# A change to a kernel

A Trainium2 kernel in Tile. Each change is traced through the code before it is run; then its result is given, and at the end why.

## The reference

~~~python
import numpy as np
import jax
import jax.numpy as jnp
def _softmax(x, axis=-1):
    return jax.nn.softmax(x, axis=axis)
def _gelu(x):
    return jax.nn.gelu(x, approximate=True)
def _silu(x):
    return jax.nn.silu(x)
def _sigmoid(x):
    return jax.nn.sigmoid(x)
def _layernorm(x, axis=-1, eps=1e-05):
    m = jnp.mean(x, axis=axis, keepdims=True)
    v = jnp.var(x, axis=axis, keepdims=True)
    return (x - m) / jnp.sqrt(v + eps)
def _scatter_add(tgt, idx, src, axis=0):
    return tgt.at[idx].add(src)
def _segment_sum(src, seg, n):
    return jax.ops.segment_sum(src, seg, n)
kernel_name = 'mk_seq_postln_d1_jaxref_r8_3449e5'
def setup_inputs(seed: int=0):
    np.random.seed(seed)
    _w = jnp.asarray
    def _L0_attn_setup():
        import jax, jax.numpy as jnp
        import numpy as np
        import math
        N_EMBD = 256
        N_HEAD = 16
        RATIO_KV = 4
        N_HEAD_KV = N_HEAD // RATIO_KV
        HEAD_DIM = N_EMBD // N_HEAD
        def alibi_slopes(n_heads):
            def pow2_slopes(n):
                start = 2 ** (-2 ** (-(math.log2(n) - 3)))
                return [start * start ** i for i in range(n)]
            if math.log2(n_heads).is_integer():
                return jnp.array(pow2_slopes(n_heads), dtype=jnp.float32)
            cp2 = 2 ** math.floor(math.log2(n_heads))
            base = pow2_slopes(cp2)
            if n_heads <= 2 * cp2:
                s = base + base[0::2]
            else:
                s = base + base[0::2] + base[1::2]
            return jnp.array(s[:n_heads], dtype=jnp.float32)
        key = jax.random.key(seed)
        ks = jax.random.split(key, 5)
        B, T = (4, 256)
        scale = 1.0 / math.sqrt(N_EMBD)
        x = jax.random.normal(ks[0], (B, T, N_EMBD), dtype=jnp.float32)
        Wq = jax.random.normal(ks[1], (N_EMBD, N_EMBD), dtype=jnp.float32) * scale
        Wk = jax.random.normal(ks[2], (N_EMBD, N_HEAD_KV * HEAD_DIM), dtype=jnp.float32) * scale
        Wv = jax.random.normal(ks[3], (N_EMBD, N_HEAD_KV * HEAD_DIM), dtype=jnp.float32) * scale
        Wo = jax.random.normal(ks[4], (N_EMBD, N_EMBD), dtype=jnp.float32) * scale
        return {'x': x, 'Wq': Wq, 'Wk': Wk, 'Wv': Wv, 'Wo': Wo}
    _L0_attn_in = _L0_attn_setup()
    def _L0_ffn_setup():
        import jax, jax.numpy as jnp
        import numpy as np
        E, H, I = (8, 256, 512)
        TOP_K = 1
        B, S = (1, 256)
        key = jax.random.key(seed)
        ks = jax.random.split(key, 7)
        std = 0.02
        return {'hidden_states': jax.random.normal(ks[0], (B, S, H), dtype=jnp.float32), 'router_w': jax.random.normal(ks[1], (E, H), dtype=jnp.float32) * std, 'gate_up_proj': jax.random.normal(ks[2], (E, H, 2 * I), dtype=jnp.float32) * std, 'down_proj': jax.random.normal(ks[3], (E, I, H), dtype=jnp.float32) * std, 'shared_gate_w': jax.random.normal(ks[4], (H, I), dtype=jnp.float32) * std, 'shared_up_w': jax.random.normal(ks[5], (H, I), dtype=jnp.float32) * std, 'shared_down_w': jax.random.normal(ks[6], (I, H), dtype=jnp.float32) * std}
    _L0_ffn_in = _L0_ffn_setup()
    _d = {'L0_attn_x': _L0_attn_in['x'], 'L0_attn_Wq': _L0_attn_in['Wq'], 'L0_attn_Wk': _L0_attn_in['Wk'], 'L0_attn_Wv': _L0_attn_in['Wv'], 'L0_attn_Wo': _L0_attn_in['Wo'], 'L0_ffn_router_w': _L0_ffn_in['router_w'], 'L0_ffn_gate_up_proj': _L0_ffn_in['gate_up_proj'], 'L0_ffn_down_proj': _L0_ffn_in['down_proj'], 'L0_ffn_shared_gate_w': _L0_ffn_in['shared_gate_w'], 'L0_ffn_shared_up_w': _L0_ffn_in['shared_up_w'], 'L0_ffn_shared_down_w': _L0_ffn_in['shared_down_w']}
    _x0 = _d['L0_attn_x']
    _d['L0_attn_x'] = jax.random.normal(jax.random.fold_in(jax.random.key(seed), 1), (2, 1024, 256), dtype=_x0.dtype)
    del _x0
    return _d
def reference(L0_attn_x, L0_attn_Wq, L0_attn_Wk, L0_attn_Wv, L0_attn_Wo, L0_ffn_router_w, L0_ffn_gate_up_proj, L0_ffn_down_proj, L0_ffn_shared_gate_w, L0_ffn_shared_up_w, L0_ffn_shared_down_w):
    def _L0_attn_ref(x, Wq, Wk, Wv, Wo):
        import jax, jax.numpy as jnp
        import numpy as np
        import math
        N_EMBD = 256
        N_HEAD = 16
        RATIO_KV = 4
        N_HEAD_KV = N_HEAD // RATIO_KV
        HEAD_DIM = N_EMBD // N_HEAD
        def alibi_slopes(n_heads):
            def pow2_slopes(n):
                start = 2 ** (-2 ** (-(math.log2(n) - 3)))
                return [start * start ** i for i in range(n)]
            if math.log2(n_heads).is_integer():
                return jnp.array(pow2_slopes(n_heads), dtype=jnp.float32)
            cp2 = 2 ** math.floor(math.log2(n_heads))
            base = pow2_slopes(cp2)
            if n_heads <= 2 * cp2:
                s = base + base[0::2]
            else:
                s = base + base[0::2] + base[1::2]
            return jnp.array(s[:n_heads], dtype=jnp.float32)
        B, T, C = x.shape
        rep = N_HEAD // N_HEAD_KV
        q = (x @ Wq).reshape(B, T, N_HEAD, HEAD_DIM).transpose(0, 2, 1, 3)
        k = (x @ Wk).reshape(B, T, N_HEAD_KV, HEAD_DIM).transpose(0, 2, 1, 3)
        v = (x @ Wv).reshape(B, T, N_HEAD_KV, HEAD_DIM).transpose(0, 2, 1, 3)
        k = jnp.repeat(k, rep, axis=1)
        v = jnp.repeat(v, rep, axis=1)
        scale = 1.0 / math.sqrt(HEAD_DIM)
        att = jnp.einsum('bhqd,bhkd->bhqk', q, k) * scale
        slopes = alibi_slopes(N_HEAD)
        pos = jnp.arange(T)
        rel = pos[None, :] - pos[:, None]
        alibi = slopes[:, None, None] * rel[None, :, :].astype(jnp.float32)
        alibi = jnp.repeat(alibi, rep, axis=0)[:N_HEAD]
        att = att + alibi[None]
        causal = jnp.triu(jnp.full((T, T), -jnp.inf, dtype=jnp.float32), k=1)
        att = att + causal[None, None]
        att = jax.nn.softmax(att.astype(jnp.float32), axis=-1).astype(q.dtype)
        y = jnp.einsum('bhqk,bhkd->bhqd', att, v)
        y = y.transpose(0, 2, 1, 3).reshape(B, T, C)
        return y @ Wo
    def _L0_ffn_ref(hidden_states, router_w, gate_up_proj, down_proj, shared_gate_w, shared_up_w, shared_down_w):
        import jax, jax.numpy as jnp
        import numpy as np
        E, H, I = (8, 256, 512)
        TOP_K = 1
        B, S = (1, 256)
        orig_shape = hidden_states.shape
        x = hidden_states.reshape(-1, H)
        T = x.shape[0]
        logits = x @ router_w.T
        top_vals, top_idx = jax.lax.top_k(logits, TOP_K)
        scores = jnp.full_like(logits, -jnp.inf)
        scores = scores.at[jnp.arange(T)[:, None], top_idx].set(top_vals)
        scores = jax.nn.sigmoid(scores.astype(jnp.float32)).astype(logits.dtype)
        xr = x[None, :, :] * scores.T[:, :, None]
        gate_up = jnp.einsum('eth,ehf->etf', xr, gate_up_proj)
        gate, up = jnp.split(gate_up, 2, axis=-1)
        routed = jnp.einsum('etf,efh->eth', up * jax.nn.silu(gate), down_proj)
        routed_sum = routed.sum(axis=0)
        shared = jax.nn.silu(x @ shared_gate_w) * (x @ shared_up_w) @ shared_down_w
        return (shared + routed_sum).reshape(orig_shape)
    x = L0_attn_x
    x = _layernorm(x + _L0_attn_ref(x, L0_attn_Wq, L0_attn_Wk, L0_attn_Wv, L0_attn_Wo), axis=-1)
    x = _layernorm(x + _L0_ffn_ref(x, L0_ffn_router_w, L0_ffn_gate_up_proj, L0_ffn_down_proj, L0_ffn_shared_gate_w, L0_ffn_shared_up_w, L0_ffn_shared_down_w), axis=-1)
    return x
_drawn_inputs = setup_inputs
def setup_inputs(seed=0):
    import zlib
    import numpy as np
    out = dict(_drawn_inputs(seed))
    spreads = {}
    factors = {'L0_ffn_router_w': 6.582,
     'L0_ffn_gate_up_proj': 6.186,
     'L0_ffn_down_proj': 6.175,
     'L0_ffn_shared_gate_w': 8.0,
     'L0_ffn_shared_up_w': 8.0,
     'L0_ffn_shared_down_w': 8.0}
    for name, (base, spread) in spreads.items():
        noise = np.random.default_rng([zlib.crc32(name.encode()), seed]).standard_normal(out[name].shape)
        drawn = base * np.exp(spread * noise) if base else spread * noise
        out[name] = jnp.asarray(drawn.astype(out[name].dtype))
    for name, factor in factors.items():
        out[name] = (out[name] * factor).astype(out[name].dtype)
    return out
~~~

## The kernel

This version passes the check below. Parts that the changes do not touch are left out, as marked.

~~~python
from contextlib import ExitStack
import concourse.bass as bass
import concourse.tile as tile
from concourse import mybir
from concourse.bass import ts
from concourse.masks import make_identity
from concourse._compat import with_exitstack
F32 = mybir.dt.float32
I32 = mybir.dt.int32
AF = mybir.ActivationFunctionType
ALU = mybir.AluOpType
AX = mybir.AxisListType
PSUM = bass.MemoryType.PSUM
P = 128
N_HEAD = 16
N_KV = 4
REP = N_HEAD // N_KV
HD = 16
PAD = 32
ROW_POS = 0
ROW_MAX = 1
ROW_HEAD = 16
EPS = 1e-5
MASKED = -3.0e38
LEAD = 10
MANUAL = {
# ... lines 27 to 31 left out
def alibi_slopes():
    start = 2.0 ** (-(2.0 ** (-(4 - 3))))
    return [start * start**i for i in range(N_KV)]
# ... lines 35 to 50 left out
):
    nc = tc.nc
    B, T, C = x.shape
    E, _, F2 = gate_up.shape
    FF = F2 // 2
    KC = C // P
    FC = FF // P
    QT = T // P
    NTT = B * QT
    TB = 512
    TPB = TB // P
    HALF = N_KV // 2
    OWN = 2
    NO = NTT - OWN
    SOON = 4
    SLOTS = (E * OWN + NO) * P
    ROW = C + 4
    NUM, WT = C, C + 1
    GROUPS = [(0, QT), (QT + TPB, TPB), (QT, TPB)]
# ... lines 70 to 72 left out
    const = ctx.enter_context(tc.tile_pool(name="const", bufs=1))
    stat = ctx.enter_context(tc.tile_pool(name="stat", bufs=4))
    attn_scope = ExitStack()
    acon = attn_scope.enter_context(tc.tile_pool(name="acon", bufs=1))
    xs = const.tile([P, NTT, ROW], F32, tag="xs", name="xs")
    wq_raw = acon.tile([P, KC, C], F32, tag="wq_raw", name="wq_raw")
    wk_raw = acon.tile([P, KC, N_KV * HD], F32, tag="wk_raw", name="wk_raw")
    wv_sb = acon.tile([P, KC, N_KV * HD], F32, tag="wv", name="wv_sb")
    wo_sb = acon.tile([P, KC, C], F32, tag="wo", name="wo_sb")
    rw_raw = acon.tile([E, C], F32, tag="rw_raw", name="rw_raw")
# ... lines 83 to 90 left out
    sh_gu = const.tile([P, KC, F2], F32, tag="sh_gu", name="sh_gu")
    sh_d = const.tile([P, FC, C], F32, tag="sh_d", name="sh_d")
# ... lines 93 to 96 left out
    for i in range(2):
        m = acon.tile([P, REP, N_KV, PAD], F32, tag=f"mneg{i}", name=f"mneg{i}")
        nc.gpsimd.memset(m, 0.0)
        mnegs.append(m)
    ident = const.tile([P, P], F32, tag="ident", name="ident")
    make_identity(nc, ident)
    neg_half = const.tile([P, 1], F32, tag="neg_half", name="neg_half")
    nc.gpsimd.memset(neg_half, -0.5)
    wq_pad = acon.tile([P, KC, REP, N_KV, PAD], F32, tag="wq_pad", name="wq_pad")
    wk_pad = acon.tile([P, KC, N_KV, PAD], F32, tag="wk_pad", name="wk_pad")
    nc.vector.memset(wk_pad, 0.0)
    nc.vector.memset(wq_pad, 0.0)
    for c in range(KC):
        nc.vector.tensor_scalar_mul(
            wq_pad[:, c, :, :, ROW_HEAD : ROW_HEAD + HD],
            wq_raw[:, c, :].rearrange("p (g r d) -> p r g d", g=N_KV, d=HD),
            scale,
        )
# ... lines 115 to 118 left out
    rowsel = acon.tile([P, 2], F32, tag="rowsel", name="rowsel")
    qbias = acon.tile([P, 1], F32, tag="qbias", name="qbias")
    slopes = acon.tile([P, N_KV], F32, tag="slopes", name="slopes")
    nc.vector.tensor_reduce(rowsel[:, 0:1], ident[:, ROW_POS::PAD], AX.X, ALU.add)
    nc.vector.tensor_reduce(rowsel[:, 1:2], ident[:, ROW_MAX::PAD], AX.X, ALU.add)
    for g, slope in enumerate(alibi_slopes()):
        nc.vector.tensor_scalar_mul(
            slopes[:, g : g + 1], ident[:, g * PAD + ROW_POS : g * PAD + ROW_POS + 1], slope
        )
    nc.vector.tensor_reduce(qbias, slopes, AX.X, ALU.add)
    kaug = acon.tile([P, T], F32, tag="kaug", name="kaug")
    nc.gpsimd.iota(
        kaug, [[1, T]], base=0, channel_multiplier=0, allow_small_or_imprecise_dtypes=True
    )
    nc.vector.tensor_scalar(kaug, kaug, rowsel[:, 0:1], rowsel[:, 1:2], ALU.mult, ALU.add)
    vs = []
    for b in range(B):
        v = acon.tile([P, QT, N_KV, PAD], F32, tag=f"v{b}", name=f"v_{b}")
        nc.gpsimd.memset(v, 0.0)
        nc.gpsimd.memset(v[:, :, :, HD : HD + 1], 1.0)
        vs.append(v)
    iota_e = const.tile([P, E], F32, tag="iota_e", name="iota_e")
    nc.gpsimd.iota(
        iota_e, [[1, E]], base=0, channel_multiplier=0, allow_small_or_imprecise_dtypes=True
    )
    ones = const.tile([P, P], F32, tag="ones", name="ones")
    nc.gpsimd.memset(ones, 1.0)
    before = const.tile([P, P], F32, tag="before", name="before")
    nc.gpsimd.affine_select(
        out=before,
        in_=ones,
        pattern=[[1, P]],
        compare_op=ALU.is_gt,
        fill=0.0,
        base=0,
        channel_multiplier=-1,
    )
    hot = const.tile([P, NTT, E], F32, tag="hot", name="hot")
    top = const.tile([P, NTT], F32, tag="top", name="top")
    first_e = const.tile([P, NTT], F32, tag="first_e", name="first_e")
    rank_f = const.tile([P, NTT], F32, tag="rank_f", name="rank_f")
    slots = const.tile([P, NTT], I32, tag="slots", name="slots")
    slots2 = const.tile([P, NTT], I32, tag="slots2", name="slots2")
    cum = const.tile([P, NTT + 1, E], F32, tag="cum", name="cum")
    nc.gpsimd.memset(cum[:, 0], 0.0)
    more_e = const.tile([P, NO], I32, tag="more_e", name="more_e")
    how_many = const.tile([P, 1], I32, tag="how_many", name="how_many")
    x1T = const.tile([P, KC, NTT * P], F32, tag="x1T", name="x1T")
    rwT = acon.tile([P, KC, E], F32, tag="rwT", name="rwT")
    logits = const.tile([P, NTT, E], F32, tag="logits", name="logits")
    slot_x = tc.dram_tile([SLOTS, ROW], F32, name="slot_x")
    z_dram = tc.dram_tile([NTT * P, C], F32, name="z_dram")
    slot_xt = slot_x.rearrange("(n p) c -> p n c", p=P)
    nc.gpsimd.iota(
        xs[:, :, NUM : NUM + 1].bitcast(I32), [[P, NTT], [0, 1]], base=0, channel_multiplier=1
    )
    nc.gpsimd.memset(xs[:, :, WT + 1 :], 0.0)
    def layernorm(t):
        st = stat.tile([P, nc.vector.BN_STATS_DIM], F32, tag="bn", name="bn")
        mv = stat.tile([P, nc.vector.BN_AGGR_DIM], F32, tag="mv", name="mv")
        rstd = stat.tile([P, 1], F32, tag="rstd", name="rstd")
        nc.vector.bn_stats(st, t)
        nc.vector.bn_aggr(mv, st)
        nc.vector.tensor_scalar_add(rstd, mv[:, 1:2], EPS)
        nc.gpsimd.tensor_tensor(rstd, rstd, neg_half, ALU.pow)
        return lambda: nc.vector.tensor_scalar(
            t, t, mv[:, 0:1], rstd, ALU.subtract, ALU.mult
        )
    def scatter(to, rows, index, last, group):
        inst = nc.gpsimd.indirect_dma_start(
            out=to,
            out_offset=bass.IndirectOffsetOnAxis(ap=index, axis=0),
            in_=rows,
            in_offset=None,
            bounds_check=last,
            oob_is_err=False,
        )
        tc.declare_no_dep(inst.ins, group=group, reason="rows differ")
        tc.add_to_no_dep_group(group, inst.ins)
    def scatter_x(tt, index):
        scatter(slot_x, xs[:, tt, :], index, SLOTS - 1, "x")
    with (
        tc.tile_pool(name="xT", bufs=1) as xTp,
        tc.tile_pool(name="qk", bufs=2) as qkp,
        tc.tile_pool(name="probT", bufs=4) as ptp,
        tc.tile_pool(name="rowmax", bufs=2) as mp,
        tc.tile_pool(name="y", bufs=2) as yp,
        tc.tile_pool(name="rt", bufs=1) as rtp,
        tc.tile_pool(name="sh", bufs=1) as shp,
        tc.tile_pool(name="ps_st", bufs=3, space=PSUM) as ps_st,
        tc.tile_pool(name="ps_y", bufs=1, space=PSUM) as ps_y,
        tc.tile_pool(name="ps_m", bufs=1, space=PSUM) as ps_m,
        tc.manual_schedule(engines=MANUAL),
    ):
        qT, kT, xT = {}, {}, {}
        empty = shp.tile([P, ROW], F32, tag="th", name="empty")
        nc.gpsimd.memset(empty, 0.0)
        nc.gpsimd.memset(empty[:, NUM : NUM + 1].bitcast(I32), NTT * P)
        nc.sync.dma_start(out=slot_xt, in_=empty.unsqueeze(1).broadcast_to([P, SLOTS // P, ROW]))
        def pj_tile(name):
            return ps_m.tile([P, 512], F32, tag="m", name=name)
        def own_tiles(b, xTb):
            xT[b] = xTb
            kT[b] = qkp.tile([P, T], F32, tag="kT", name=f"kT_{b}")
            qT[b] = qkp.tile([P, REP, T], F32, tag="qT", name=f"qT_{b}")
        def project(dst, b, w, cols):
            for c in range(KC):
                nc.tensor.matmul(
                    dst, lhsT=w(c), rhs=xT[b][:, c, cols], start=(c == 0), stop=(c == KC - 1)
                )
        def wq_of(r):
            return lambda c: wq_pad[:, c, r].rearrange("p g d -> p (g d)")
        def wk_of(c):
            return wk_pad[:, c].rearrange("p g d -> p (g d)")
        def turn_x(b, i):
            if b not in xT:
                xTb = ptp.tile([P, KC, T], F32, tag="pT", name=f"xT_{b}")
                own_tiles(b, xTb)
            tp = ps_st.tile([P, KC, 512], F32, tag="st", name="xtp")
            for c in range(KC):
                for j in range(4):
                    nc.tensor.transpose(tp[:, c, ts(j, P)], xs[:, b * QT + i + j, ts(c, P)], ident)
            nc.scalar.copy(xT[b][:, :, i * P : (i + 4) * P], tp)
        def do_kv(b, i):
            cols = slice(i * P, (i + 4) * P)
            pj = ps_st.tile([P, 2, 512], F32, tag="st", name="kvpj")
            project(pj[:, 0], b, wk_of, cols)
            nc.vector.tensor_add(kT[b][:, cols], pj[:, 0], kaug[:, cols])
            pv = pj[:, 1, : 4 * N_KV * HD].rearrange("p (j g d) -> p j g d", j=4, d=HD)
            for j in range(4):
                for c in range(KC):
                    nc.tensor.matmul(
                        pv[:, j].rearrange("p g d -> p (g d)"),
                        lhsT=xT[b][:, c, ts(i + j, P)],
                        rhs=wv_sb[:, c, :],
                        start=(c == 0),
                        stop=(c == KC - 1),
                    )
            nc.scalar.copy(vs[b][:, i : i + 4, :, 0:HD], pv)
        def do_q(b, r, i):
            cols = slice(i * P, (i + 4) * P)
            pj = ps_st.tile([P, 2, 512], F32, tag="st", name="qpj")
            for j in range(2):
                project(pj[:, j], b, wq_of(r + j), cols)
                nc.scalar.activation(qT[b][:, r + j, cols], pj[:, j], AF.Identity, bias=qbias)
        def projections():
            halves = [(b, i) for b in range(B) for i in range(0, QT, 4)][1:]
            pieces = [(4, lambda h=halves[0]: turn_x(*h))]
            for h, after in zip(halves, [*halves[1:], None]):
                pieces.append((11, lambda h=h: do_kv(*h)))
                pieces.append((14, lambda h=h: do_q(h[0], 0, h[1])))
                if after:
                    pieces.append((4, lambda h=after: turn_x(*h)))
                pieces.append((14, lambda h=h: do_q(h[0], 2, h[1])))
            return pieces
        def first_projections():
            own_tiles(0, xTp.tile([P, KC, T], F32, tag="xT", name="xT_0"))
            cols = slice(0, 512)
            warm = ps_st.tile([P, 2, 512], F32, tag="st", name="warm")
            zeros = mnegs[0].rearrange("p r g d -> p (r g d)")
            for i in range(2):
                nc.tensor.matmul(warm[:, i], lhsT=zeros[:, :P], rhs=zeros, start=True, stop=True)
            tp = ps_st.tile([P, KC, 512], F32, tag="st", name="xtp0")
            for c in range(KC):
                for j in range(4):
                    nc.tensor.transpose(tp[:, c, ts(j, P)], xs[:, j, ts(c, P)], ident)
            nc.scalar.copy(xT[0][:, 0, cols], tp[:, 0])
            nc.vector.tensor_copy(xT[0][:, 1, cols], tp[:, 1])
            do_kv(0, 0)
            for r in range(0, REP, 2):
                do_q(0, r, 0)
        def s_units(b, qt):
            units = [(0, REP, qt, 1)]
            done = 0
            while done < qt:
                n = 4 if qt - done >= 4 else 2 if qt - done >= 2 else 1
                units += [(r, 4 // n, done, n) for r in range(0, REP, 4 // n)]
                done += n
            return [(b, qt, *u) for u in units]
        rowmax, parts = {}, {}
        def start_s(unit, h):
            b, qt, r0, nr, key, n = unit
            if (b, qt) not in rowmax:
                rowmax[b, qt] = (
                    mp.tile([P, N_KV, REP, P], F32, tag="diag", name="diag"),
                    mp.tile([P, N_KV, REP, 4], F32, tag="past", name="past", bufs=6),
# ... lines 305 to 307 left out
            sp = ps_st.tile([P, HALF, 512], F32, tag="st", name="s_ps")
            mms = []
            for r in range(nr):
                for j in range(HALF):
                    rows = slice((h * HALF + j) * PAD, (h * HALF + j + 1) * PAD)
                    mms.append(
                        lambda r=r, j=j, rows=rows: nc.tensor.matmul(
                            sp[:, j, r * n * P : (r + 1) * n * P],
                            lhsT=qT[b][rows, r0 + r, ts(qt, P)],
                            rhs=kT[b][rows, key * P : (key + n) * P],
                            start=True,
                            stop=True,
                        )
                    )
            return sp, mms
        def end_s(unit, h, sp, last):
            b, qt, r0, nr, key, n = unit
            diag, past = rowmax[b, qt]
            gs = slice(h * HALF, (h + 1) * HALF)
            if key != qt:
                nc.vector.tensor_reduce(
                    past[:, gs, r0 : r0 + nr, parts[b, qt][key]],
                    sp.rearrange("p j (r k) -> p j r k", r=nr),
                    AX.X,
                    ALU.max,
                    negate=True,
                )
                return
            nc.scalar.copy(diag[:, gs].rearrange("p g r k -> p g (r k)"), sp)
            if last:
                nc.gpsimd.affine_select(
                    out=diag,
                    in_=diag,
                    pattern=[[0, REP * N_KV], [-1, P]],
                    compare_op=ALU.is_ge,
                    fill=MASKED,
                    base=0,
                    channel_multiplier=1,
                )
                for k in range(2):
                    ks = slice(k * HALF, (k + 1) * HALF)
                    at(
                        slot + 2 + k,
                        lambda ks=ks: nc.vector.tensor_reduce(
                            past[:, ks, :, 0], diag[:, ks], AX.X, ALU.max, negate=True
                        ),
                    )
        qS = {}
        def join_maxima(b, qt):
            past = rowmax.pop((b, qt))[1]
            nc.vector.tensor_reduce(
                mnegs[qt % 2][:, :, :, ROW_MAX].rearrange("p r g -> p g r"),
                past[:, :, :, : len(parts[b, qt])],
                AX.X,
                ALU.min,
            )
        def spread_maxima(b, qt):
            mT = ps_m.tile([P, REP, P], F32, tag="m", name="mT")
            for r in range(REP):
                nc.tensor.transpose(
                    mT[:, r, :], mnegs[qt % 2][:, r].rearrange("p g d -> p (g d)"), ident
                )
            q = mp.tile([P, REP, P], F32, tag="qS", name="qS")
            nc.vector.tensor_add(q, qT[b][:, :, ts(qt, P)], mT)
            qS[b, qt] = q
        probs, yTs = {}, {}
        def start_t(b, qt, kt, h):
            tp = ps_st.tile([P, HALF, 512], F32, tag="st", name="t_ps")
            mms = []
            for j in range(HALF):
                rows = slice((h * HALF + j) * PAD, (h * HALF + j + 1) * PAD)
                mms.append(
                    lambda j=j, rows=rows: nc.tensor.matmul(
                        tp[:, j, :],
                        lhsT=kT[b][rows, ts(kt, P)],
                        rhs=qS[b, qt][rows].rearrange("p r q -> p (r q)"),
                        start=True,
                        stop=True,
                    )
                )
            return tp, mms
        def end_t(b, qt, kt, h, tp):
            if (b, qt, kt) not in probs:
                if kt == qt:
                    p = ptp.tile([P, N_KV, 512], F32, tag="pD", name="pD", bufs=2)
                else:
                    p = ptp.tile([P, N_KV, 512], F32, tag="pT", name="pT")
                probs[b, qt, kt] = p
            p = probs[b, qt, kt][:, h * HALF : (h + 1) * HALF, :]
            if kt != qt:
                nc.scalar.activation(p, tp, AF.Exp)
                return
            nc.scalar.copy(p, tp)
            nc.gpsimd.affine_select(
                out=p,
                in_=p,
                pattern=[[0, HALF * REP], [1, P]],
                compare_op=ALU.is_ge,
                fill=MASKED,
                base=0,
                channel_multiplier=-1,
            )
            at(slot + 1, lambda: nc.scalar.activation(p, p, AF.Exp))
        def product(b, qt, kt, start, stop):
            p = probs.pop((b, qt, kt))
            if start:
                yTs[b, qt] = ps_y.tile([P, 512], F32, tag="y", name="yT")
            for g in range(N_KV):
                nc.tensor.matmul(
                    yTs[b, qt][g * PAD : (g + 1) * PAD],
                    lhsT=vs[b][:, kt, g, :],
                    rhs=p[:, g, :],
                    start=start,
                    stop=stop,
                )
            if stop:
                posts.append([slot + 1, finish(b, qt)])
                posts[-1].append(next(posts[-1][1]))
        def finish(b, qt):
            tt = b * QT + qt
            y_raw = yp.tile([P, REP, P], F32, tag="y_raw", name="y_raw")
            y_n = yp.tile([P, N_KV, REP, HD], F32, tag="y_n", name="y_n")
            y_nT = yp.tile([P, KC, P], F32, tag="y_nT", name="y_nT")
            nc.scalar.copy(y_raw.rearrange("p r q -> p (r q)"), yTs.pop((b, qt)))
            yield 2, 1
            yq = ps_m.tile([P, REP, N_KV, PAD], F32, tag="m", name="yq")
            for r in range(REP):
                nc.tensor.transpose(yq[:, r].rearrange("p g d -> p (g d)"), y_raw[:, r, :], ident)
            rs = stat.tile([P, REP, N_KV], F32, tag="rs", name="rs")
            nc.vector.reciprocal(rs, yq[:, :, :, HD])
            nc.vector.tensor_mul(
                y_n.rearrange("p g r d -> p r g d"),
                yq[:, :, :, 0:HD],
                rs.unsqueeze(3).broadcast_to([P, REP, N_KV, HD]),
            )
            yield 1, 1
            tp = ps_m.tile([P, KC, P], F32, tag="m", name="ytp")
            for c in range(KC):
                nc.tensor.transpose(
                    tp[:, c, :], y_n.rearrange("p g r d -> p (g r d)")[:, ts(c, P)], ident
                )
            nc.scalar.copy(y_nT, tp)
            yield 4, 1
            o_ps = ps_m.tile([P, C], F32, tag="m", name="o_ps")
            for c in range(KC):
# ... lines 453 to 457 left out
            def end_norm():
                if norm:
                    norm.pop()()
            if s_queue:
                at(slot + 2, end_norm)
                yield 1, 4
            else:
                end_norm()
                yield 1, 1
            end_norm()
            tp = ps_m.tile([P, KC, P], F32, tag="m", name="x1tp")
            for c in range(KC):
                nc.tensor.transpose(tp[:, c, :], xs[:, tt, ts(c, P)], ident)
            nc.scalar.copy(x1T[:, :, ts(tt, P)], tp)
            yield 2, 1
            lg = ps_m.tile([P, E], F32, tag="m", name="lg")
            for c in range(KC):
# ... lines 475 to 483 left out
        def route(k):
            t0, n = GROUPS[k]
            k0 = sum(g[1] for g in GROUPS[:k])
            full = [P, n, E]
            ts_ = slice(t0, t0 + n)
            hot_, top_, first_, rank_ = hot[:, ts_], top[:, ts_], first_e[:, ts_], rank_f[:, ts_]
            nc.vector.tensor_reduce(top_, logits[:, ts_], AX.X, ALU.max)
            nc.scalar.activation(xs[:, ts_, WT], top_, AF.Exp, scale=-1.0)
            nc.vector.tensor_tensor(
                hot_, logits[:, ts_], top_.unsqueeze(2).broadcast_to(full), ALU.is_equal
            )
            nc.vector.tensor_scalar_mul(hot_, hot_, -float(E))
            nc.vector.tensor_add(hot_, hot_, iota_e.unsqueeze(1).broadcast_to(full))
            nc.vector.tensor_reduce(first_, hot_, AX.X, ALU.min)
            nc.vector.tensor_tensor(
                hot_, hot_, first_.unsqueeze(2).broadcast_to(full), ALU.is_equal
            )
            for t in range(n):
                nc.vector.tensor_add(cum[:, k0 + t + 1], cum[:, k0 + t], hot[:, t0 + t])
            nc.vector.tensor_scalar_add(xs[:, ts_, WT], xs[:, ts_, WT], 1.0)
            nc.vector.reciprocal(xs[:, ts_, WT], xs[:, ts_, WT])
            yield 2, 2
            rank = ps_m.tile([P, QT, E], F32, tag="m", name="rank")[:, :n]
            rank2 = rank.rearrange("p t e -> p (t e)")
            nc.tensor.matmul(
                rank2, lhsT=before, rhs=hot_.rearrange("p t e -> p (t e)"), start=True, stop=False
            )
            nc.tensor.matmul(
# ... lines 512 to 514 left out
                start=False,
                stop=True,
            )
            place_f = rtp.tile([P, QT, E], F32, tag="place_f", name="place_f")[:, :n]
            slot_f = rtp.tile([P, QT], F32, tag="slot_f", name="slot_f")[:, :n]
            past_f = rtp.tile([P, QT], F32, tag="past_f", name="past_f")[:, :n]
            nc.vector.tensor_mul(place_f, rank, hot_)
            nc.vector.tensor_reduce(rank_, place_f, AX.X, ALU.add)
            nc.vector.tensor_scalar(
                past_f, rank_, float(OWN * P), float(SLOTS), ALU.is_ge, ALU.mult
            )
            nc.vector.tensor_scalar(first_, first_, float(E), float(OWN * P), ALU.add, ALU.mult)
# ... lines 527 to 531 left out
        def shared_pieces(tb):
            h = []
            def gate_and_up(f):
                if not h:
                    h.append(mp.tile([P, FC, TB], F32, tag="diag", name="h_sh"))
                gu = ps_st.tile([P, 2, TB], F32, tag="st", name="gu_sh")
# ... lines 538 to 547 left out
                th = shp.tile([P, TB], F32, tag="th", name="th")
# ... lines 549 to 555 left out
            def down(i):
                dp = ps_st.tile([P, 2, TB], F32, tag="st", name="dp_sh")
# ... lines 558 to 566 left out
                for j in range(2):
                    tt = tb * TPB + i + j
                    z = shp.tile([P, C], F32, tag="z", name="z_sh", bufs=2)
# ... lines 570 to 575 left out
        steps, first = [], {}
        for b, qt in order:
# ... lines 578 to 580 left out
        slot = 0
        deferred, posts, products = [], [], []
        seen, routed = set(), 0
        tail = [p for tb in (0, 1, 3) for p in shared_pieces(tb)]
        def at(when, what):
            deferred.append((when, what))
        def run(*bursts):
            bursts = [list(m) for m in bursts]
            while any(bursts):
                for m in bursts:
                    for mm in m[:HALF]:
                        mm()
                    del m[:HALF]
        def after_burst():
            for d in [d for d in deferred if d[0] <= slot]:
                deferred.remove(d)
                d[1]()
        def advance(p):
            p[2] = next(p[1], None)
            if p[2] is None:
                posts.remove(p)
            else:
                p[0] = slot + p[2][1]
        def pieces(room):
            while room > 0:
                for p in posts:
                    if p[0] <= slot and p[2][0] <= room:
                        room -= p[2][0] + 2
                        advance(p)
                        break
                else:
                    return
        def maxima():
            n = 0
            for k in order:
                if slot == 2 * first[k] - 3:
                    join_maxima(*k)
                if slot == 2 * first[k] - 2:
                    spread_maxima(*k)
                    n += 1
            return n
        def gap(room):
            nonlocal slot
            after_burst()
            if products and products[0][0] <= slot:
                product(*products.pop(0)[1])
                room -= 4
            room -= 4 * maxima()
            pieces(room)
            slot += 1
        def wide_gap(n):
            nonlocal slot, routed
            after_burst()
            if routed < len(GROUPS):
                t0, k = GROUPS[routed]
                if seen.issuperset(range(t0, t0 + k)):
                    posts.append([slot, route(routed)])
                    posts[-1].append(next(posts[-1][1]))
                    routed += 1
            if products and products[0][0] <= slot + 1:
                product(*products.pop(0)[1])
            if len(posts) > 2:
                advance(posts[0])
            maxima()
            pieces(4)
            slot += 1
            for _ in range(min(n, len(tail))):
                tail.pop(0)()
            after_burst()
            maxima()
            pieces(5)
            slot += 1
        first_projections()
        rps = ps_m.tile([P, KC, E], F32, tag="m", name="rps")
        for c in range(KC):
            nc.tensor.transpose(rps[:, c, :], rw_raw[:, ts(c, P)], ident[:E, :E])
        nc.vector.tensor_copy(rwT, rps)
        fill = projections()
        total = left = sum(p[0] for p in fill)
        slot = -LEAD
        for k in range(LEAD):
            unit = s_queue.pop(0)
            sps = [start_s(unit, h) for h in range(2)]
            run(*[m for _, m in sps])
            for h in range(2):
                end_s(unit, h, sps[h][0], h == 1)
            while fill and left * LEAD > total * (LEAD - 1 - k):
                left -= fill[0][0]
                fill.pop(0)[1]()
            gap(0)
        for n, (b, qt, kt) in enumerate(steps):
            last = n + 1 == len(steps) or steps[n + 1][:2] != (b, qt)
            made = []
            if kt != qt:
                made.append((2 * n + 2, (b, qt, kt, kt == 0, False)))
            if last:
                ready = max(2 * n + 2, 2 * first[b, qt] + 4)
                made.append((ready, (b, qt, qt, qt == 0, True)))
            if s_queue:
                unit = s_queue.pop(0)
                for h in range(2):
                    t = start_t(b, qt, kt, h)
                    s = start_s(unit, 1 - h)
                    run(t[1], s[1])
                    end_t(b, qt, kt, h, t[0])
                    end_s(unit, 1 - h, s[0], h == 1)
                    if h == 1:
                        products += made
                    gap(6)
            else:
                t = [start_t(b, qt, kt, h) for h in range(2)]
                run(t[0][1], t[1][1])
                for h in range(2):
                    end_t(b, qt, kt, h, t[h][0])
                products += made
                wide_gap(1)
# ... lines 697 to 702 left out
    with (
        tc.tile_pool(name="wgu", bufs=1) as wgup,
        tc.tile_pool(name="zt", bufs=1) as zp,
        tc.tile_pool(name="h", bufs=2) as hp,
        tc.tile_pool(name="act", bufs=2) as actp,
        tc.tile_pool(name="slot", bufs=4) as slp,
        tc.tile_pool(name="ps_gu", bufs=2, space=PSUM) as ps_gu,
        tc.tile_pool(name="ps_d", bufs=2, space=PSUM) as ps_d,
        tc.tile_pool(name="ps_t", bufs=2, space=PSUM) as ps_t,
        tc.tile_pool(name="rt2", bufs=1) as rtp,
        tc.manual_schedule(engines=MANUAL | {mybir.EngineType.SP}),
    ):
        wgu = wgup.tile([P, E, KC, F2], F32, tag="wgu", name="wgu")
        wd = wgup.tile([P, E, FC, C], F32, tag="wd", name="wd")
        def load(e):
            nc.sync.dma_start(out=wgu[:, e], in_=gate_up[e].rearrange("(c p) f -> p c f", p=P))
            nc.sync.dma_start(out=wd[:, e], in_=down[e].rearrange("(c p) n -> p c n", p=P))
        zts = []
        for i in range(4):
            z = zp.tile([P, OWN, C], F32, tag=f"zt{i}", name=f"zt{i}")
            nc.gpsimd.memset(z, 0.0)
            zts.append(z)
        def place_more():
            upto = rtp.tile([P, E, E], F32, tag="upto", name="upto")
            nc.gpsimd.memset(upto, 1.0)
            nc.gpsimd.affine_select(
                out=upto,
                in_=upto,
                pattern=[[1, E], [-1, E]],
                compare_op=ALU.is_ge,
                fill=0.0,
                base=0,
                channel_multiplier=0,
            )
            def iota(n, step, base, name):
                t = rtp.tile([P, n], F32, tag=name, name=name)
                nc.gpsimd.iota(
                    t,
                    [[step, n]],
                    base=base,
                    channel_multiplier=0,
                    allow_small_or_imprecise_dtypes=True,
                )
                return t
# ... lines 747 to 749 left out
            count = ps_t.tile([P, E], F32, tag="t", name="count")
            nc.tensor.matmul(count, lhsT=ones, rhs=cum[:, NTT], start=True, stop=True)
            n_e = rtp.tile([P, E], F32, tag="n_e", name="n_e")
            many = rtp.tile([P, E, NO], F32, tag="many", name="many")
            ends = rtp.tile([P, E], F32, tag="ends", name="ends")
            begin = rtp.tile([P, E], F32, tag="begin", name="begin")
            pairs = rtp.tile([P, E, E], F32, tag="pairs", name="pairs")
            further = rtp.tile([P, E], F32, tag="further", name="further")
            jump = rtp.tile([P, NTT], F32, tag="jump", name="jump")
            past_f = rtp.tile([P, NTT], F32, tag="past_f", name="past_f")
            place_f = rtp.tile([P, NTT, E], F32, tag="place_a", name="place_a")
# ... lines 761 to 786 left out
            past_e = rtp.tile([P, NO, E], F32, tag="many", name="past_e")
            tile_f = rtp.tile([P, NO], F32, tag="tile_f", name="tile_f")
# ... lines 789 to 799 left out
        def shared(tb):
            xin = x1T[:, :, ts(tb, TB)]
            h = hp.tile([P, FC, TB], F32, tag="h", name="h")
            for f in range(FC):
                gp = ps_gu.tile([P, TB], F32, tag="g", name="gp")
                up = ps_gu.tile([P, TB], F32, tag="u", name="up")
# ... lines 806 to 814 left out
                sg = actp.tile([P, TB], F32, tag="sg", name="sg")
# ... lines 816 to 818 left out
        def shared_down(tb, h):
            for i in range(TPB):
                dp = ps_d.tile([P, C], F32, tag="d", name="dp")
# ... lines 822 to 830 left out
                z = actp.tile([P, C], F32, tag="z", name="z")
                nc.vector.tensor_add(z, xs[:, tt, :C], dp)
                nc.sync.dma_start(out=z_dram[ts(tt, P), :], in_=z)
        def fetch(first, n):
            row = slp.tile([P, n, ROW], F32, tag="row", name="row")
            nc.sync.dma_start(out=row, in_=slot_xt[:, first : first + n])
            return row
# ... lines 838 to 851 left out
        def weigh(row, n):
            for i in range(n):
                nc.vector.tensor_scalar_mul(
                    row[:, i, :C], row[:, i, :C], row[:, i, WT : WT + 1]
                )
        def turn(row, n):
            tp = ps_t.tile([P, KC, n, P], F32, tag="t", name="xtp")
            for i in range(n):
                for c in range(KC):
                    nc.tensor.transpose(tp[:, c, i, :], row[:, i, ts(c, P)], ident)
            xT = slp.tile([P, KC, n * P], F32, tag="xT", name="slot_xT", bufs=2)
            nc.scalar.copy(xT, tp.rearrange("p c n q -> p c (n q)"))
            return xT
# ... lines 865 to 879 left out
        def gate_and_up(xT, e):
            h = hp.tile([P, FC, OWN * P], F32, tag="h", name="slot_h")
            for f in range(0, FC, 2):
                gp = ps_gu.tile([P, 2, OWN * P], F32, tag="g", name="gp")
                up = ps_gu.tile([P, 2, OWN * P], F32, tag="u", name="up")
# ... lines 885 to 895 left out
                sg = actp.tile([P, 2, OWN * P], F32, tag="sg", name="sg")
# ... lines 897 to 899 left out
        def down_and_norm(row, z, h, e):
            def dps(i):
                dp = ps_d.tile([P, C], F32, tag="d", name="dp")
                for f in range(FC):
                    nc.tensor.matmul(
                        dp,
                        lhsT=h[:, f, ts(i, P)],
                        rhs=wd[:, e, f, :],
                        start=(f == 0),
                        stop=(f == FC - 1),
                    )
                return dp
            norm_and_store(row, z, OWN, dps)
        def gate_and_up_more(xT, e):
            gp = ps_gu.tile([P, FF], F32, tag="g", name="gp")
            up = ps_gu.tile([P, FF], F32, tag="u", name="up")
# ... lines 916 to 924 left out
            sg = actp.tile([P, FF], F32, tag="sg", name="sg")
            nc.scalar.activation(sg, gp, AF.Silu)
            h = slp.tile([P, FF], F32, tag="more_h", name="more_h", bufs=2)
            nc.vector.tensor_mul(h, sg, up)
            return h
        def turn_h(h):
            tp = ps_t.tile([P, FC, P], F32, tag="t", name="htp")
            for f in range(FC):
                nc.tensor.transpose(tp[:, f, :], h[:, ts(f, P)], ident)
            hT = slp.tile([P, FC, P], F32, tag="hT", name="slot_hT", bufs=2)
            nc.scalar.copy(hT, tp)
            return hT
        def down_and_norm_more(row, z, hT, e):
            def dps(i):
                dp = ps_d.tile([P, C], F32, tag="d", name="dp")
                for f in range(FC):
                    nc.tensor.matmul(
                        dp,
                        lhsT=hT[:, f, :],
                        rhs=wd[:, bass.ds(e, 1), f, :],
                        start=(f == 0),
                        stop=(f == FC - 1),
                    )
                return dp
            norm_and_store(row, z, 1, dps)
        def expert_of(j):
            return nc.values_load(
                more_e[0:1, j : j + 1],
                engines=(mybir.EngineType.PE,),
                min_val=0,
                max_val=E - 1,
                skip_runtime_bounds_check_because="a count of at most E, bounded by E - 1",
            )
# ... lines 958 to 1021 left out
_INS = [
# ... lines 1023 to 1034 left out
_OUTS = [((2, 1024, 256), "float32")]
def kernel(**inputs):
# ... lines 1037 to 1043 left out
    for name in _INS:
        a = _np.ascontiguousarray(inputs[name])
        arrays[f"in_{name}_dram"] = a
        args.append(
            nc.dram_tensor(
# ... lines 1049 to 1051 left out
    for i, (shape, dtype) in enumerate(_OUTS):
        dt = _mybir.dt.from_np(_np.dtype(dtype))
        args.append(nc.dram_tensor(f"out_{i}_dram", shape, dt, kind="ExternalOutput").ap())
# ... lines 1055 to 1060 left out
~~~

## The check

Each version is built for the chip and then run in the instruction-level simulator with its race detector on. The run must end, and the outputs must be finite and agree with the reference within bounds. A version can fail by a data race, a semaphore race, a deadlock, NaN or inf, wrong values, a read of memory that it has not written, or a refusal by the build. The simulator fills memory that was never written with NaN and refuses most reads of bytes that still belong to an earlier tile. Tile gives a tile its slot at its first write; tiles of one tag take their slots in the order in which the code first writes them, while other ready work may be reordered; a deadlock over slots is found when the kernel is built.

## Change 1, to the kernel above

~~~diff
--- before.py
+++ after.py
@@ -131,6 +131,17 @@
         kaug, [[1, T]], base=0, channel_multiplier=0, allow_small_or_imprecise_dtypes=True
     )
     nc.vector.tensor_scalar(kaug, kaug, rowsel[:, 0:1], rowsel[:, 1:2], ALU.mult, ALU.add)
+    causal = acon.tile([P, P], F32, tag="causal", name="causal")
+    nc.gpsimd.memset(causal, -MASKED)
+    nc.gpsimd.affine_select(
+        out=causal,
+        in_=causal,
+        pattern=[[-1, P]],
+        compare_op=ALU.is_ge,
+        fill=MASKED,
+        base=0,
+        channel_multiplier=1,
+    )
     vs = []
     for b in range(B):
         v = acon.tile([P, QT, N_KV, PAD], F32, tag=f"v{b}", name=f"v_{b}")
@@ -243,7 +254,6 @@
             cols = slice(i * P, (i + 4) * P)
             pj = ps_st.tile([P, 2, 512], F32, tag="st", name="kvpj")
             project(pj[:, 0], b, wk_of, cols)
-            nc.vector.tensor_add(kT[b][:, cols], pj[:, 0], kaug[:, cols])
             pv = pj[:, 1, : 4 * N_KV * HD].rearrange("p (j g d) -> p j g d", j=4, d=HD)
             for j in range(4):
                 for c in range(KC):
@@ -254,16 +264,17 @@
                         start=(c == 0),
                         stop=(c == KC - 1),
                     )
+            nc.vector.tensor_add(kT[b][:, cols], pj[:, 0], kaug[:, cols])
             nc.scalar.copy(vs[b][:, i : i + 4, :, 0:HD], pv)
         def do_q(b, r, i):
             cols = slice(i * P, (i + 4) * P)
             pj = ps_st.tile([P, 2, 512], F32, tag="st", name="qpj")
             for j in range(2):
                 project(pj[:, j], b, wq_of(r + j), cols)
-                nc.scalar.activation(qT[b][:, r + j, cols], pj[:, j], AF.Identity, bias=qbias)
+            nc.scalar.activation(qT[b][:, r : r + 2, cols], pj, AF.Identity, bias=qbias)
+        halves = [(b, i) for b in range(B) for i in range(0, QT, 4)][1:]
         def projections():
-            halves = [(b, i) for b in range(B) for i in range(0, QT, 4)][1:]
-            pieces = [(4, lambda h=halves[0]: turn_x(*h))]
+            pieces = []
             for h, after in zip(halves, [*halves[1:], None]):
                 pieces.append((11, lambda h=h: do_kv(*h)))
                 pieces.append((14, lambda h=h: do_q(h[0], 0, h[1])))
@@ -285,8 +296,9 @@
             nc.scalar.copy(xT[0][:, 0, cols], tp[:, 0])
             nc.vector.tensor_copy(xT[0][:, 1, cols], tp[:, 1])
             do_kv(0, 0)
-            for r in range(0, REP, 2):
-                do_q(0, r, 0)
+            do_q(0, 0, 0)
+            do_q(0, 2, 0)
+            turn_x(*halves[0])
         def s_units(b, qt):
             units = [(0, REP, qt, 1)]
             done = 0
@@ -333,25 +345,30 @@
                     negate=True,
                 )
                 return
-            nc.scalar.copy(diag[:, gs].rearrange("p g r k -> p g (r k)"), sp)
-            if last:
+            if not last:
+                nc.vector.tensor_tensor(
+                    diag[:, gs].rearrange("p g r k -> p (g r) k"),
+                    sp.rearrange("p j (r k) -> p (j r) k", r=REP),
+                    causal.unsqueeze(1).broadcast_to([P, HALF * REP, P]),
+                    ALU.min,
+                )
+            else:
+                nc.scalar.copy(diag[:, gs].rearrange("p g r k -> p g (r k)"), sp)
                 nc.gpsimd.affine_select(
-                    out=diag,
-                    in_=diag,
-                    pattern=[[0, REP * N_KV], [-1, P]],
+                    out=diag[:, gs],
+                    in_=diag[:, gs],
+                    pattern=[[0, REP * HALF], [-1, P]],
                     compare_op=ALU.is_ge,
                     fill=MASKED,
                     base=0,
                     channel_multiplier=1,
                 )
-                for k in range(2):
-                    ks = slice(k * HALF, (k + 1) * HALF)
-                    at(
-                        slot + 2 + k,
-                        lambda ks=ks: nc.vector.tensor_reduce(
-                            past[:, ks, :, 0], diag[:, ks], AX.X, ALU.max, negate=True
-                        ),
-                    )
+            at(
+                slot + (1 + last if slot < 0 else 2 + 2 * last),
+                lambda: nc.vector.tensor_reduce(
+                    past[:, gs, :, 0], diag[:, gs], AX.X, ALU.max, negate=True
+                ),
+            )
         qS = {}
         def join_maxima(b, qt):
             past = rowmax.pop((b, qt))[1]
@@ -407,7 +424,10 @@
                 base=0,
                 channel_multiplier=-1,
             )
-            at(slot + 1, lambda: nc.scalar.activation(p, p, AF.Exp))
+            at(
+                slot + (3 + h if qt >= 3 else 1),
+                lambda: nc.scalar.activation(p, p, AF.Exp),
+            )
         def product(b, qt, kt, start, stop):
             p = probs.pop((b, qt, kt))
             if start:
@@ -463,7 +483,7 @@
                 yield 1, 4
             else:
                 end_norm()
-                yield 1, 1
+                yield 1, 1 + slot % 2
             end_norm()
             tp = ps_m.tile([P, KC, P], F32, tag="m", name="x1tp")
             for c in range(KC):
@@ -674,7 +694,7 @@
             if kt != qt:
                 made.append((2 * n + 2, (b, qt, kt, kt == 0, False)))
             if last:
-                ready = max(2 * n + 2, 2 * first[b, qt] + 4)
+                ready = max(2 * n + 2, 2 * first[b, qt] + (7 if qt >= 3 else 4))
                 made.append((ready, (b, qt, qt, qt == 0, True)))
             if s_queue:
                 unit = s_queue.pop(0)
~~~

### Trace

1. Hunks in order.
 - Hunk 1: new `causal` [128,128] F32 in `acon` (bufs=1), 512 bytes per partition, GpSimd memset plus select.
 - Hunks 2 and 3 (`do_kv`, `do_q`): `tensor_add` into `kT` moves below the `pv` matmuls; two ScalarE activations become one over `pj` (two banks, tag "st"); `halves` is hoisted.
 - Hunk 4: `turn_x(*halves[0])` moves from `fill` to `first_projections`.
 - Hunk 5 (`end_s`): one half of `diag` is masked by a VectorE min, the other by copy plus a half-sized select; each half reduces at its own slot.
 - Hunk 6: the diagonal Exp on tag "pD" is deferred by 3+h when qt >= 3.
 - Hunk 7: a yield in `finish` becomes `1, 1 + slot % 2`.
 - Hunk 8: `ready` uses 7 for qt >= 3.

2. `causal` is first filled with `-MASKED` = 3.0e38, finite in fp32. The select keeps it where `channel - k >= 0`, else writes -3.0e38. Min with a score therefore gives the score at keys k <= q and -3.0e38 beyond. That matches the select on the other half: pattern `[[0, REP*HALF],[-1,P]]`, 8 x 128 elements for a half of shape [128,2,4,128]. GpSimd writes all of `causal` before VectorE reads it, and Tile orders them.

3. Operands of the min: out `(g r) k` is [128,8,128]; in0 `sp` [128,2,512] split with r=4 is [128,8,128]; in1 is a stride-0 broadcast to the same shape. The Trainium skill's PSUM page allows VectorE at most one tensor input from PSUM. Here only `sp` is PSUM, `causal` is SBUF, output F32 SBUF. The GpSimd select touches only `diag` in SBUF. All are legal.

4. Space: does 512 bytes still fit?
 - `const`: 16640 + 8192 + 4096 + 512 + 64 + 1024 + 512 + 320 + 544 + 96 + 16384 + 512 = 48896; `stat` 640.
 - `acon`: 6144 + 4096 + 4096 + 1024 + 96 + 4096 + 8192 + 64 = 27808, plus 512 = 28320.
 - Others: xT 8192, qk 40960, probT 49152, rowmax 22016, y 8192, rt 320, sh 4096.
 - Total: 210784. The SBUF page gives about 208 KiB usable, leaving about 2,000 bytes. Any tile in left-out lines would count against that. The printed lines fit, but not by much.

5. `do_kv`: `pj[:,0]` is one bank and `pv` is in the other. The add reads bank 0 after `project` has finished it, and the ScalarE copy reads bank 1. The later `start` flags act on bank 1 only. `do_q`: one activation reads [128,2,512] over two banks and writes `qT[b][:, r:r+2, cols]`, same shape. ScalarE waits for both j groups. Each destination element keeps its source and bias.

6. `turn_x(0,4)` early: `xT[0]` exists because `own_tiles` ran first, so no `ptp` tile is made. It writes columns 512 to 1023, which `do_kv(0,4)` reads from `fill`. The total falls from 129 to 125; at k=9 the test is `left*10 > 0`, so everything in `fill` is emitted before step 0. Remaining pieces still run kv, q, turn, q. The first lead units need tiles 0 to 3 only: counts 1+2+3+4 = 10 = LEAD. The `xs` loads sit in left-out lines; a late load only holds TensorE.

7. `diag` has two slots, and VectorE now performs the first write. Could that write wait for a reduction that is later on VectorE's own queue? Lead diagonal units are 0, 1, 3, 6, at slots -10, -9, -7, -4.
 - Tile 0: reductions in `gap(-9)` and `gap(-8)`. Tile 1: `gap(-8)` and `gap(-7)`.
 - Tile 2 is written at slot -7, before `gap(-7)`. It takes tile 0's slot, whose last reduction was emitted in `gap(-8)`. The deferral of 1 and 2 is just enough.
 - Tile 3 at slot -4 takes tile 1's slot, free after -7.

8. The same in the main loop. A diagonal unit at step n writes half 1 at slot 2n (reduced at 2n+2) and half 0 at 2n+1 (reduced at 2n+5). The tile two later starts at least 1+2 = 3 steps on, slot 2n+6, even for qt 0 and 1 in succession. Unit 10 gives reductions at 2 and 5, while the next diagonal is unit 15 at slot 10. Again every read precedes the reuse.

9. Is the diagonal's part of `past` complete before `join_maxima`? F=0: last reduction at -8, join at -3. F=6: -2 against 9. F=10: 5 against 17. In the main loop 2F-15 against 2F-3, and `after_burst` precedes `maxima` in a gap. The two halves write disjoint `gs`, and each lambda captures the locals of its own call. Tag "diag" also holds `h_sh`. If the last score step is n and ends on qt 1 then 0, the older diag is finished at 2n+1. The first tail piece is popped at 2n+3, and the next `h_sh` comes several pops later than 2n+5. No cycle.

10. Does the delayed Exp still come before `product`? The step list is left out. The printed code treats `kt != qt` and `last` separately and ties the diagonal's `ready` to `first`, which fits the diagonal being a block's first step F. Its Exps fall at 2F+3 and 2F+5, or 2F+3 and 2F+4 in the wide phase. The block's last step is F+qt, so `ready` is at least 2F+2qt+2, which is 2F+8 at qt=3. For qt=7 it is 2F+16. The new 7 never decides. For qt < 3 the old delay stays, so 2F+2 at most against 2F+4.

11. "pD" has two slots: block i+2's first ScalarE write comes at least one whole block after block i's last step, and `ready` is unchanged for qt >= 3. ScalarE copy, GpSimd select and ScalarE Exp on the same bytes remain in that program order, with Tile supplying the waits.

12. Hunk 7 delays a post by one slot at odd slots, only once `s_queue` is empty. `end_norm` has already run by then, and the single "m" tile of the previous stage has been read before the yield. Later stages allocate and drain their own. The closing drain and the full `route` are left out; nothing printed depends on the exact slot, since `route` starts from `seen`.

13. The riskiest new access is the VectorE min into tile 2 of "diag" at slot -7. It is closed by the `1 + last` deferral, which puts tile 0's last reduction in `gap(-8)`. Residual doubt: the narrow space margin, the unseen step list and the unseen drain. No printed line leads to a failure, so the forecast is that the version passes.

Verdict before the run: it passes the check (chance of passing: 87 in 100).

### Result

The version passed the check.

## Why change 1 passed

A near version produced NaN or inf:

~~~text
NonfiniteError: dt.float32@t_ps_547_set:[[1024, 128], [1, 1024]]_acted has 12 nonfinite elements, 0.0091552734375%
~~~

From that version to this one:

~~~diff
--- before.py
+++ after.py
@@ -365,5 +365,5 @@
                 )
             at(
-                slot + 1 + last,
+                slot + (1 + last if slot < 0 else 2 + 2 * last),
                 lambda: nc.vector.tensor_reduce(
                     past[:, gs, :, 0], diag[:, gs], AX.X, ALU.max, negate=True
@@ -412,15 +412,21 @@
                 probs[b, qt, kt] = p
             p = probs[b, qt, kt][:, h * HALF : (h + 1) * HALF, :]
-            nc.scalar.activation(p, tp, AF.Exp)
-            if kt == qt:
-                nc.gpsimd.affine_select(
-                    out=p,
-                    in_=p,
-                    pattern=[[0, HALF * REP], [1, P]],
-                    compare_op=ALU.is_ge,
-                    fill=0.0,
-                    base=0,
-                    channel_multiplier=-1,
-                )
+            if kt != qt:
+                nc.scalar.activation(p, tp, AF.Exp)
+                return
+            nc.scalar.copy(p, tp)
+            nc.gpsimd.affine_select(
+                out=p,
+                in_=p,
+                pattern=[[0, HALF * REP], [1, P]],
+                compare_op=ALU.is_ge,
+                fill=MASKED,
+                base=0,
+                channel_multiplier=-1,
+            )
+            at(
+                slot + (3 + h if qt >= 3 else 1),
+                lambda: nc.scalar.activation(p, p, AF.Exp),
+            )
         def product(b, qt, kt, start, stop):
             p = probs.pop((b, qt, kt))
@@ -689,5 +695,5 @@
                 made.append((2 * n + 2, (b, qt, kt, kt == 0, False)))
             if last:
-                ready = max(2 * n + 2, 2 * first[b, qt] + 4)
+                ready = max(2 * n + 2, 2 * first[b, qt] + (7 if qt >= 3 else 4))
                 made.append((ready, (b, qt, qt, qt == 0, True)))
             if s_queue:
~~~

The riskiest place is the diagonal Exp in `end_t`. Its input already holds score plus ALiBi minus the causal row maximum, so allowed keys give at most about zero. Future keys have no such bound: the first slope is 2^-0.5, about 0.707, and over 127 positions adds about 89.8, beyond the fp32 exp limit of about 88.7.

The passing code does `nc.scalar.copy(p, tp)`, then a select with `fill=MASKED`, and only later `nc.scalar.activation(p, p, AF.Exp)`. The future entries are -3.0e38 before the exponential and become zero. The near version ran `nc.scalar.activation(p, tp, AF.Exp)` straight from PSUM and selected `fill=0.0` afterwards. Its message names `t_ps_547` with `_acted`: 12 of 131072 elements, 0.00916%, which fits a few corner elements (likely diagonal; the message gives no indices). The later select would have overwritten them, but the check counts inf on the way.

This order already stood in the kernel before the change; the change only delays the Exp. The delay is safe because `ready`, at least 2F+2qt+2 for qt >= 3 if the diagonal is a block's first step F, follows both Exps at 2F+5 at the latest. The rule comes from the code's arithmetic and the message.

On a chip. No chip run of this version is shown, and a pass in the simulator leaves that open.

The trace in hindsight. The forecast was right. Steps 7, 8 and 10 decided it by showing that reductions precede reuse of "diag" and that the delayed Exps precede `product`. The space sum recounts to 210784, leaving about 2,000 bytes, and the fill total falls from 129 to 125. Step 11 noted copy, select, Exp order but did not ask what Exp would do to unmasked future keys, the fault of the near version. Steps 6 to 10 rest on the unseen `order` and step list; step 10 infers that the diagonal comes first. The result settles the doubt about space, and those about the step list and the drain for the simulator only.

To carry over. When an Exp is moved around a causal mask, check the largest unmasked exponent, here slope times distance over the row maximum, and check that every deferred Exp is emitted before its product.
